# A change to a kernel

A Trainium2 kernel in raw Bass. Each change is traced through the code before it is run; then its result is given, and at the end why.

## The inputs

From the reference program:

~~~python
kernel_name = 'mk_flamingo_gated_d2_seqx_r4_7e93fa'
~~~

The reference program's inputs, by name, type and shape:

~~~text
x: float32 [4, 1024, 256]
ctx_1024: float32 [4, 154, 256]
g_xattn: float32 [2]
g_ffn: float32 [2]
L0_xattn_Wq: float32 [256, 256]
L0_xattn_bq: float32 [256]
L0_xattn_Wk: float32 [256, 256]
L0_xattn_bk: float32 [256]
L0_xattn_Wv: float32 [256, 256]
L0_xattn_bv: float32 [256]
L0_xattn_Wo: float32 [256, 256]
L0_xattn_bo: float32 [256]
L0_ffn_gate_w: float32 [256, 64]
L0_ffn_shared_gate_w: float32 [256, 1]
L0_ffn_shared_gate_up_w: float32 [256, 1024]
L0_ffn_shared_down_w: float32 [512, 256]
L0_ffn_expert_gate_up_w: float32 [64, 256, 256]
L0_ffn_expert_down_w: float32 [64, 128, 256]
L1_ffn_W_exp: float32 [256, 1024]
L1_ffn_b_exp: float32 [1024]
L1_ffn_up_weights: float32 [10, 512, 2, 2]
L1_ffn_up_bias: float32 [1024]
L1_ffn_down_weights: float32 [10, 512, 2, 2]
L1_ffn_W_con: float32 [1024, 256]
L1_ffn_b_con: float32 [256]
L1_ffn_down_bias: float32 [256]
~~~

## The kernel

This version passes the check below. Parts that the changes do not touch are left out, as marked.

~~~python
from collections import deque
from contextlib import ExitStack
import numpy as np
import concourse.bass as bass
from concourse import mybir
F32 = mybir.dt.float32
F32R = mybir.dt.float32r
BF16 = mybir.dt.bfloat16
F16 = mybir.dt.float16
I32 = mybir.dt.int32
U32 = mybir.dt.uint32
ALU = mybir.AluOpType
# ... lines 13 to 15 left out
BATCH, SEQ, DIM = 4, 1024, 256
KEYS = 154
REST = KEYS - P
HEADS = 16
HD = DIM // HEADS
PAIRS = HEADS // 2
GROUPS = HEADS // 4
TOKENS = BATCH * SEQ
TILES = TOKENS // P
HALF = 512
HT = HALF // P
HALVES = TOKENS // HALF
CD = DIM // P
STACK = 96
NK = HEADS + PAIRS
EXPERTS, TOPK, CAP = 64, 8, 128
INNER, SHARED = 128, 512
SK = SHARED // P
HID = 1024
HB = HID // P
STAGES = 10
INSIDE = 7
# ... lines 38 to 55 left out
CHUNKS = [(h, g, j) for h in range(HALVES) for g in range(GROUPS) for j in range(5)]
PRODUCTS = ((0, 0), (1, 0), (0, 1))
class Ring:
    def __init__(self, aps, full=None, free=None):
        self.aps, self.full, self.free, self.turn = list(aps), full, free, {}
    def book(self, key, count=1):
        for i in range(count):
            self.turn[key, i] = len(self.turn)
    def place(self, key, i=0):
        return self.turn[key, i] % len(self.aps)
    def lap(self, key, i=0):
        return self.turn[key, i] // len(self.aps)
    def ap(self, key, i=0):
        return self.aps[self.place(key, i)]
    def vacant(self, key, i=0):
        return self.free[self.place(key, i)], self.lap(key, i)
    def filled(self, key, i=0):
        return self.full[self.place(key, i)], self.lap(key, i) + 1
    def freed(self, key, i=0):
        return self.free[self.place(key, i)], self.lap(key, i) + 1
    def fills(self, key, i=0):
        return self.full[self.place(key, i)]
    def frees(self, key, i=0):
# ... lines 79 to 85 left out
class Stream:
    def __init__(self, plan):
        self.plan, self.steps = plan, deque()
    def add(self, name, steps):
        self.steps.extend((name, s) for s in steps)
        return name
    def step(self, n=1):
        for _ in range(n):
            if self.steps:
                self.plan.extend(self.steps.popleft()[1])
    def finish(self, name):
        while any(n == name for n, _ in self.steps):
            self.step()
    def drain(self):
        while self.steps:
# ... lines 101 to 118 stand in the diff
    keys.add("keys", keys_steps(0, ahead=1))
    queries.add("queries", query_steps(0))
# ... lines 121 to 123 left out
    while keys.steps or queries.steps:
# ... lines 125 to 130 left out
    early, late = Stream(plan), Stream(plan)
    needed, later = {}, {}
    def start(n):
        h, g, j = CHUNKS[n]
# ... lines 135 to 141 stand in the diff
                needed.setdefault(h + 1, []).append(early.add(("queries", h + 1), query_steps(h + 1)))
            if h % 2 == 0 and h + 2 < HALVES:
# ... lines 144 to 156 stand in the diff
            plan.append(("weight", n - 2))
# ... lines 158 to 167 stand in the diff
    return plan
def shared_steps(h):
    steps = [[("sh_load", 0)], [("sh_weights",), ("sh_split", 0)]] if h == 0 else []
    steps.append([("sh_up", h, 0)])
    steps += [[("sh_inner", h, k), ("sh_up", h, k + 1)] for k in range(SK - 1)]
    steps.append([("sh_inner", h, SK - 1)])
    if h + 1 < HALVES:
        steps[-4].append(("sh_load", h + 1))
        steps[-1].append(("sh_split", h + 1))
    return steps + [[("sh_down", h, two)] for two in range(HT // 2)]
def fuse_steps():
    steps = []
    for which in range(2):
        first = which * INSIDE * HB
        inside = [[("matrix", first), ("matrix", first + 1)]] + [[] for _ in range(INSIDE * HB - 1)]
        for n in range(INSIDE * HB):
            if n + 2 < INSIDE * HB:
                inside[n].append(("matrix", first + n + 2))
            inside[n].append(("inside", first + n))
# ... lines 187 to 195 left out
    plan = [("load_expert", e) for e in range(3)]
# ... lines 197 to 232 left out
def burst(h, b, peak):
    up = [("up", h, BURST * b + k) for k in range(BURST)]
    peak = peak + [None] * (4 - len(peak))
    units = [up[0], up[1], peak[0], up[2], peak[1], up[3], peak[2], ("out", h, b, 0), peak[3]]
    return [u for u in units if u]
def beside(h, c):
    units, peak = [], []
# ... lines 240 to 280 left out
def plan_last():
    plan = [("fetch", 0), ("load_k1", 0, 0), ("load_k1", 0, 1), ("load_v1", 0)]
    late = Stream(plan)
# ... lines 284 to 333 left out
    for unit in plan:
        if unit[0] in counts:
            ring.book(unit, counts[unit[0]])
def build(nc, D, out):
    ctx = ExitStack()
    with ctx:
# ... lines 340 to 345 left out
        score_bank, o_bank, o_bank1, out_bank = bank[0:5], bank[5], bank[2], bank[3:5]
        first, experts, last = plan_first(), plan_experts(), plan_last()
        norm_no = {u[1:]: i for i, u in enumerate(v for v in first + last if v[0] == "stats")}
        misc = Ring(bank[6:8], sems("misc_full", 2), sems("misc_free", 2))
        for plan in (first, experts):
# ... lines 351 to 353 left out
        late = Ring(bank[3:5], sems("late_full", 2), sems("late_free", 2))
# ... lines 355 to 363 left out
        stats = [sb(f"stats{i}", [P, HT, 6], F32) for i in range(2)]
        moments = [sb(f"moments{i}", [P, HT, 2], F32) for i in range(2)]
        vareps = [sb(f"vareps{i}", [P, HT], F32) for i in range(2)]
        rstd = [sb(f"rstd{i}", [P, HT], F32) for i in range(2)]
# ... lines 368 to 381 left out
        with ExitStack() as scope:
# ... lines 383 to 395 left out
            before = s0("mask_sums", [P, 2, EXPERTS], BF16)
            k_raw = s0("k_raw0", [STACK, NK, P], F32)
            k_stack = [s0(f"k_stack{i}", [P, NK, P], F32R) for i in range(2)]
            values = [s0(f"values{i}", [P, 2, HEADS, 32], F32) for i in range(2)]
# ... lines 400 to 402 left out
            turned = [s0(f"turned{i}", [P, GROUPS, HALF], F32) for i in range(2)]
            normed = s0("normed", [P, HT, DIM], F32)
            rows = s0("rows", [P, HT, ROW], F32)
            q_feats, row_feats = (s0(f"{n}_feats", [P, CD, HALF], F32) for n in ("q", "row"))
            att = s0("att", [P, HT, DIM], F32)
            sums = [s0(f"sums{i}", [P, HEADS], F32) for i in range(2)]
            probs = s0("probs", [P, HT, EXPERTS], F32)
            small = [s0(f"small{i}", [P, 8, HT], F32) for i in range(2)]
            top = [s0(f"top{i}", [P, HT, TOPK], F32) for i in range(2)]
# ... lines 412 to 498 left out
        sh_split, sh_mult, sh_inner_set, matrix_set, across_set = (
            sem(n) for n in ("sh_split", "sh_mult", "sh_inner_set", "matrix_set", "across_set"))
        x_first, x_att, hid_cast, con_split, out_added = (
            sem(n) for n in ("x_first", "x_att", "hid_cast", "con_split", "out_added"))
        tanh_done, keys_rounded, queries_rounded, clip_act, logged, exped, kept = (
# ... lines 504 to 507 left out
        scored, weighed, placed, turned_got, gated, downed, out_made = (
# ... lines 509 to 516 left out
        def tensor_program(T):
            def turn(kind, ring, key, src):
# ... lines 519 to 527 left out
            def key_pair(b, p):
                key = ("key_pair", b, p)
                if p == 0:
                    T.wait_ge(ctx_in, 16 * (b + 1))
                if p % 2 == 0:
                    c = 4 * b + p // 2
                    T.wait_ge(wk_in[c % 2], 16 * (c // 2 + 1))
                if misc.lap(key):
                    T.wait_ge(*misc.vacant(key))
                wk = wk_stack[(4 * b + p // 2) % 2]
                for a in range(2):
                    for c in range(CD):
                        m = T.matmul(misc.ap(key)[0:STACK, a * KEYS:(a + 1) * KEYS], wk[:, c, 2 * (p % 2) + a, :],
                                     ctx_t[:, c, 0:KEYS], start=c == 0, stop=c == CD - 1)
                m.then_inc(misc.fills(key), 1)
# ... lines 543 to 553 left out
            def turn_q(h):
                if h == 0:
                    T.wait_ge(ident_in, 16)
                turn(("q", h), misc, ("turn_q", h), normed)
            def project_q(h, mo):
                key = ("project_q", h, mo)
                if mo == 0:
                    if h == 0:
                        T.wait_ge(wq_in, 32)
                    T.wait_ge(*misc.freed(("turn_q", h), CD - 1))
                T.wait_ge(*misc.vacant(key))
                for c in range(CD):
                    m = T.matmul(misc.ap(key), wq[:, c, mo * P:(mo + 1) * P], q_feats[:, c, :],
                                 start=c == 0, stop=c == CD - 1)
                m.then_inc(misc.fills(key), 1)
            def attention_scores(n, base, size, free, q_stacks, k_stacks, row):
                h, g, j = CHUNKS[n]
                q, k, to = q_stacks[h % len(q_stacks)], k_stacks[h // 2 % 2], score_bank[n % size]
# ... lines 572 to 599 left out
            def weigh(group, part):
                if part == 0:
                    if group % (2 * GROUPS) == 0:
                        T.wait_ge(*misc.freed(("values", group // (2 * GROUPS))))
                    if group:
                        T.wait_ge(kept, group)
                attention_weigh(group, part, 0, weighted, values[group // (2 * GROUPS) % 2], weights, o_bank)
# ... lines 607 to 613 left out
            def normalize(h, t):
                turn_back(("normalize", h, t), h, t, turned[h % 2], GROUPS * (h + 1))
            def turn_att(h):
                key = ("turn_att", h)
                for c in range(CD):
                    T.wait_ge(*misc.vacant(key, c))
                    for t in range(HT):
                        if c == 0:
                            T.wait_ge(*misc.freed(("normalize", h, t)))
                        m = T.transpose(misc.ap(key, c)[:, t * P:(t + 1) * P], att[:, t, c * P:(c + 1) * P], ident[:, :])
                    m.then_inc(misc.fills(key, c), 1)
            def project_o(h, two):
                key = ("project_o", h, two)
                if two == 0:
                    if h == 0:
                        T.wait_ge(wo_in, 16)
                    T.wait_ge(*misc.freed(("turn_att", h), CD - 1))
                T.wait_ge(*misc.vacant(key))
                for i in range(2):
                    t = 2 * two + i
                    for c in range(CD):
                        m = T.matmul(misc.ap(key)[:, i * DIM:(i + 1) * DIM], row_feats[:, c, t * P:(t + 1) * P],
                                     wo[:, c, :], start=c == 0, stop=c == CD - 1)
                m.then_inc(misc.fills(key), 1)
            def turn_rows(h):
                turn(("r", h), misc, ("turn_rows", h), rows)
            def gate(h):
                key = ("gate", h)
                if h == 0:
                    T.wait_ge(gate_w_in, 16)
                T.wait_ge(*misc.freed(("turn_rows", h), CD - 1))
                T.wait_ge(*misc.vacant(key))
                for t in range(HT):
                    for c in range(CD):
                        m = T.matmul(misc.ap(key)[:, t * NL:(t + 1) * NL], row_feats[:, c, t * P:(t + 1) * P],
                                     gate_w[:, c, :], start=c == 0, stop=c == CD - 1)
                m.then_inc(misc.fills(key), 1)
            def count(h):
# ... lines 652 to 666 left out
            def sh_up(h, k):
# ... lines 668 to 816 left out
            def out_part(h, b, k):
# ... lines 818 to 821 left out
                for t in range(HT):
                    if n == 0 and t % 2 == 0:
                        T.wait_ge(*late.freed(("sh_down", HALVES - 1, t // 2)))
# ... lines 825 to 832 left out
            units = {"key_pair": key_pair, "values": project_values, "turn_q": turn_q, "project_q": project_q,
                     "scores": scores, "weigh": weigh, "normalize": normalize, "turn_att": turn_att,
                     "project_o": project_o, "turn_rows": turn_rows, "gate": gate, "count": count,
                     "sh_up": sh_up, "sh_down": sh_down, "inside": inside, "turn_up": turn_up, "place": place,
                     "tokens": list_tokens, "turn": turn_got, "gate_up": gate_up, "down": down,
                     "turn_q1": turn_q1, "peak": peak, "peaks": turn_peaks, "scores1": scores1,
                     "weigh1": weigh1, "normalize1": normalize1, "turn_f": turn_f, "up": up, "out": out_part}
            for n, plan in enumerate((first, experts, last)):
                if n:
                    T.drain().then_inc(stage_over, 1)
                    T.wait_ge(stage_over, 5 * n)
                for name, *of in plan:
                    if name in units:
                        units[name](*of)
        def scalar_program(A):
            def evacuate(ring, key, dst, i=0):
                A.wait_ge(*ring.filled(key, i))
                return A.activation(dst, ring.ap(key, i), ACT.Copy)
            def split_round(b, n, raw, stack, rows_, scale, behind):
# ... lines 852 to 869 stand in the diff
                A.wait_ge(*misc.filled(key))
                A.activation(q_stage[:, 0, mo, :], misc.ap(key), ACT.Identity,
                             bias=bq[:, mo:mo + 1]).then_inc(queries_rounded, 1)
            def clip(n):
                if n % 5 in ON_ACT:
                    if n >= 9:
                        A.wait_ge(weighed, weighed_by(n - 9))
                    A.wait_ge(scored, n + 1)
                    A.activation(weights[n % 9][:, :], score_bank[n % 5], ACT.Relu, scale=-1.0).then_inc(clip_act, 1)
            def log(n):
# ... lines 880 to 884 left out
                A.activation(weights[n % 9][:, :], weights[n % 9][:, :], ACT.Ln, bias=1.0,
                             scale=1.0 if on_act else -1.0).then_inc(logged, 1)
# ... lines 887 to 910 stand in the diff
                A.activation(small[h % 2][:, 1, :], logits[:, :, EXPERTS], ACT.Exp,
                             scale=-1.0).then_inc(misc.frees(key), 1)
            def sh_weights():
                A.wait_ge(sgu_in, 16)
                for n in range(2):
                    part = slice(n * 2 * SHARED, (n + 1) * 2 * SHARED)
                    A.activation(w_sgu[:, 0, part], staging[:, part], ACT.Copy).then_inc(sh_rounded, 1)
            def sh_split_(h):
                if h:
                    A.wait_ge(*shared_banks(h - 1).filled(("sh_up", h - 1, SK - 1), 1))
                A.wait_ge(sh_in, 16 * (h + 1))
                A.activation(sh_parts[:, 0], sh_feats[:, :], ACT.Copy).then_inc(sh_rounded, 1)
                if h == 0:
                    A.wait_ge(sd_in, 16)
                    A.activation(w_sd[:, 0], staging[:, 0:SK * DIM], ACT.Copy).then_inc(sh_rounded, 1)
            def sh_up(h, k):
                n, key = SK * h + k, ("sh_up", h, k)
                if n >= 3:
                    A.wait_ge(sh_inner_set, n - 2)
                A.wait_ge(*shared_banks(h).filled(key, 0))
                A.activation(sh_silu[n % 3][:, :], shared_banks(h).ap(key, 0), ACT.Silu).then_inc(shared_banks(h).frees(key, 0), 1)
            def sh_inner_(h, k):
                n = SK * h + k
                if h and k == 0:
                    A.wait_ge(*shared_banks(h - 1).filled(("sh_down", h - 1, 1)))
                A.wait_ge(*shared_banks(h).freed(("sh_up", h, k), 1))
                A.activation(sh_inner[:, 0, k, :], sh_silu[n % 3][:, :], ACT.Copy).then_inc(sh_rounded, 1)
# ... lines 938 to 946 left out
            def inside(n):
                key, which, k = ("inside", n), n // (INSIDE * HB), n % HB
                buf, width = (w_con, DIM) if which else (bf_u, DIM + 1)
                A.wait_ge(*fused.filled(key))
                A.activation(buf[:, k, 0:width], fused.ap(key)[:, 0:width], ACT.Copy).then_inc(fused.frees(key), 1)
            def across(n, k):
                which, s, src, dst, width = ACROSS[n]
                if n == 0 and k == 0:
                    A.wait_ge(*fused.freed(("inside", INSIDE * HB - 1)))
                    A.wait_ge(sh_split, 4)
# ... lines 957 to 972 left out
            def turn_got(e):
# ... lines 974 to 976 left out
                A.activation(got_t[e % 3][:, :, :].rearrange("p c n -> p (c n)"), bank[e % 2][:, 0:CD * P],
                             ACT.Copy).then_inc(got_turned, 1)
# ... lines 979 to 983 left out
            def key_split1(b, n):
                part = slice(n * NK // 4, (n + 1) * NK // 4)
# ... lines 986 to 988 left out
                A.activation(k1_stack[b % 2][0:ROWS1, part, :], k1_raw[n % 2][:, :, :],
                             ACT.Copy).then_inc(keys_rounded, 1)
# ... lines 991 to 995 left out
            def turn_peaks(h):
                if h:
                    A.wait_ge(max_in[(h - 1) % 2], 64 * ((h - 1) // 2 + 1))
                A.wait_ge(*wide.filled(("peaks", h)))
                A.activation(peak_t[:, 0, :], wide.ap(("peaks", h))[0:HEADS, :], ACT.Copy,
                             scale=-1.0).then_inc(peak_rounded, 1)
            def exp1(n):
                if n >= 6:
                    A.wait_ge(weighed, 2 * KEPT1 + weighed_by(n - 6))
                A.wait_ge(scored, FIRST + n + 1)
                A.activation(weights1[n % 6][:, :], score_bank[n % 2], ACT.Exp).then_inc(exped, 1)
            def weigh1(group, part):
                if part:
                    if group >= 2:
                        A.wait_ge(*wide.filled(("normalize1", (group - 2) // GROUPS, (group - 2) % GROUPS)))
                    A.wait_ge(weighed, 2 * KEPT1 + 2 * group + 2)
                    A.activation(turned1[group % 2][:, :], o_bank1, ACT.Copy).then_inc(kept, 1)
            def split_up(q):
                cols = slice(q * P, (q + 2) * P)
                if q == 0:
                    A.wait_ge(*late.freed(("sh_down", HALVES - 1, 1)))
                A.activation(up_hi[:, :, cols], w_up[:, :, cols], ACT.Copy).then_inc(w_rounded, 1)
            def split_con(q):
                A.activation(con_hi[:, q:q + 4, :], w_con[:, q:q + 4, :], ACT.Copy).then_inc(w_rounded, 1)
            def turn_f(h):
                if h:
                    A.wait_ge(*wide.filled(("up", h - 1, HB - 1)))
                for c in range(CD):
                    evacuate(wide, ("turn_f", h), feats[:, 0, c, :], c).then_inc(feats_rounded, 1)
            def up(h, k):
# ... lines 1026 to 1028 left out
                A.wait_ge(*wide.filled(key))
                A.activation(whole[n % 2][:, :], wide.ap(key), ACT.Gelu,
                             bias=hid_bias[:, k:k + 1]).then_inc(wide.frees(key), 1)
# ... lines 1032 to 1039 stand in the diff
                     "turn_q1": turn_q1, "peaks": turn_peaks, "exp1": exp1, "weigh1": weigh1,
                     "split_up": split_up, "split_con": split_con, "turn_f": turn_f, "up": up}
            for n, plan in enumerate((first, experts, last)):
                if n:
                    A.drain().then_inc(stage_over, 1)
                    A.wait_ge(stage_over, 5 * n)
                for name, *of in plan:
                    if name in units:
                        units[name](*of)
        def vector_program(V):
            own = Own()
            def norm_stats(kind, h):
                n = norm_no[kind, h]
                for t in range(HT):
                    V.bn_stats(stats[n % 2][:, t, :], x[:, HT * h + t, :]).then_inc(ln_bn, 1)
                for t in range(HT):
                    V.wait_ge(ln_bn, HT * n + t + 1)
                    m = V.bn_aggr(moments[n % 2][:, t, :], stats[n % 2][:, t, :])
                m.then_inc(ln_stats, 1)
            def stats_(kind, h):
                if kind == "q":
                    V.wait_ge(x_in[h], 16)
                elif kind == "r":
                    V.wait_ge(*misc.freed(("project_o", h, 1)))
# ... lines 1064 to 1071 left out
            def norm(kind, h):
                n = norm_no[kind, h]
                if kind == "q":
                    to = normed
                    if h:
                        V.wait_ge(*misc.filled(("turn_q", h - 1), CD - 1))
                elif kind == "r":
                    to = rows
                    if h:
                        V.wait_ge(*misc.filled(("turn_rows", h - 1), CD - 1))
                        V.wait_ge(rows_out, 16 * h)
                else:
                    to = normed1
# ... lines 1085 to 1088 left out
                    if (kind, h) != ("q1", 0):
                        V.wait_ge(*wide.filled(last_turn, CD - 1))
                V.wait_ge(ln_rstd, n + 1)
# ... lines 1092 to 1098 stand in the diff
                        V.wait_ge(keys_rounded, 4 * b)
                    else:
                        V.wait_ge(bk_in, 16)
                        V.wait_ge(pool_set, POOL_FIRST)
                view = misc.ap(key)[0:STACK, 0:2 * KEYS].rearrange("p (a k) -> p a k", a=2)
                bias = bk[:, 2 * p:2 * p + 2].unsqueeze(2)
                V.wait_ge(*misc.filled(key))
                V.tensor_tensor(k_raw[:, 2 * p:2 * p + 2, :], view[:, :, 0:P], bias.to_broadcast([STACK, 2, P]), ALU.add)
                V.tensor_tensor(k_raw[:, HEADS + p, :].rearrange("p (j k) -> p j k", k=32)[:, 2 * s:2 * s + 2, 0:REST],
                                view[:, :, P:KEYS], bias.to_broadcast([STACK, 2, REST]),
                                ALU.add).then_inc(misc.frees(key), 1)
            def split_rest(n, done, raw, stack, scale):
                part = slice(n * NK // 4, (n + 1) * NK // 4)
                V.wait_ge(keys_rounded, done)
# ... lines 1113 to 1119 stand in the diff
                if b >= 2:
                    V.wait_ge(weighed, 4 * GROUPS * (b - 1))
                if b == 0:
                    V.wait_ge(wv_in, 32)
                V.wait_ge(*misc.filled(key))
                V.tensor_tensor(to[:, 0, :, 0:HD], by(misc.ap(key)[:, 0:DIM]), by(bv[:, :]), ALU.add)
                for j in range(4):
                    r = slice(32 * j, 32 * j + REST)
# ... lines 1128 to 1134 stand in the diff
                                       q_stage[:, 0, mo, :].bitcast(F32), ALU.add,
                                       ALU.subtract).then_inc(misc.frees(key), 1)
            def clip(n):
                if n % 5 not in ON_ACT:
                    if n >= 9:
                        V.wait_ge(weighed, weighed_by(n - 9))
                    V.wait_ge(scored, n + 1)
                    V.tensor_scalar(weights[n % 9][:, :], score_bank[n % 5], 0.0, None, ALU.min).then_inc(clip_dve, 1)
            def weight(n):
# ... lines 1144 to 1150 stand in the diff
                V.wait_ge(dve_own, own.n)
# ... lines 1152 to 1169 stand in the diff
                V.tensor_reduce(s[:, 0, :], logits, AX.X, ALU.max).then_inc(dve_own, own.up())
                V.wait_ge(dve_own, own.n)
                V.tensor_tensor(probs[:, :, :], logits, s[:, 0, :].unsqueeze(2).to_broadcast([P, HT, EXPERTS]),
                                ALU.subtract).then_inc(shifted, 1)
            def top_(h):
                s, pr = small[h % 2], probs
                V.wait_ge(*misc.freed(("gate", h)))
                V.tensor_reduce(s[:, 2, :], pr[:, :, :], AX.X, ALU.add)
# ... lines 1178 to 1183 left out
                V.tensor_tensor(pr[:, :, :], pr[:, :, :], s[:, 4, :].unsqueeze(2).to_broadcast([P, HT, EXPERTS]),
                                ALU.mult).then_inc(dve_own, own.up())
                V.wait_ge(dve_own, own.n)
                for t in range(HT):
                    m = V.max(top[h % 2][:, t, :], pr[:, t, :])
                m.then_inc(dve_own, own.up())
            def pick(h):
                s, pr, tp = small[h % 2], probs, top[h % 2]
                V.wait_ge(dve_own, own.n)
                for t in range(HT):
                    V.match_replace(picked[:, t, :], tp[:, t, :], pr[:, t, :], -1.0)
# ... lines 1195 to 1200 stand in the diff
                V.wait_ge(dve_own, own.n)
# ... lines 1202 to 1208 stand in the diff
                    if t:
                        V.wait_ge(dve_own, own.n)
                    elif h:
                        V.wait_ge(summed, h)
                    m = V.tensor_tensor(new, new if t else old, masks[:, t, :], ALU.add)
# ... lines 1214 to 1219 stand in the diff
                                       ALU.add).then_inc(misc.frees(key), 1)
                V.wait_ge(*misc.freed(key))
# ... lines 1222 to 1233 left out
            def sh_weights():
                for n in range(2):
                    part = slice(n * 2 * SHARED, (n + 1) * 2 * SHARED)
                    V.wait_ge(sh_rounded, n + 1)
                    V.tensor_tensor(w_sgu[:, 1, part], staging[:, part], w_sgu[:, 0, part].bitcast(F32),
                                    ALU.subtract).then_inc(sh_split, 1)
            def sh_split_(h):
                V.wait_ge(sh_rounded, 3 if h == 0 else SH_ROUNDED(h, 0))
                V.tensor_tensor(sh_parts[:, 1], sh_feats[:, :], sh_parts[:, 0].bitcast(F32),
                                ALU.subtract).then_inc(sh_split, 1)
                if h == 0:
                    V.wait_ge(sh_rounded, 4)
                    V.tensor_tensor(w_sd[:, 1], staging[:, 0:SK * DIM], w_sd[:, 0].bitcast(F32),
                                    ALU.subtract).then_inc(sh_split, 1)
            def sh_up(h, k):
                n, key = SK * h + k, ("sh_up", h, k)
                V.wait_ge(*shared_banks(h).freed(key, 0))
                V.wait_ge(*shared_banks(h).filled(key, 1))
# ... lines 1252 to 1258 left out
            def sh_down(h, two):
                key = ("sh_down", h, two)
                V.wait_ge(*shared_banks(h).filled(key))
# ... lines 1262 to 1349 left out
            def key_split1(b, n):
                part = slice(n * NK // 4, (n + 1) * NK // 4)
# ... lines 1352 to 1360 left out
            def peak(h, t, two):
                key = ("peak", h, t, two)
                for i in range(2):
                    p = 2 * two + i
                    view = wide.ap(key, i)[:, 0:2 * KEYS].rearrange("p (a k) -> p a k", a=2)
                    V.wait_ge(*wide.filled(key, i))
# ... lines 1367 to 1373 left out
            def normalize1(h, g):
                key, to = ("normalize1", h, g), att1[g % 2]
# ... lines 1376 to 1378 left out
                V.wait_ge(*wide.filled(key))
# ... lines 1380 to 1408 left out
            def out_add(h, b, k):
                if k == BURST - 1:
# ... lines 1411 to 1414 left out
                    for two in range(HT // 2):
                        xs = x[:, HT * h + 2 * two:HT * h + 2 * two + 2, :].rearrange("p i f -> p (i f)")
                        if b:
# ... lines 1418 to 1427 stand in the diff
                     "key_split1": key_split1, "turn_q1": turn_q1, "peak": peak, "peaks": turn_peaks,
                     "normalize1": normalize1, "split_up": split_up, "split_con": split_con,
                     "turn_f": turn_f, "up": up, "out": out_add}
            for n, plan in enumerate((first, experts, last)):
                if n:
                    V.drain().then_inc(stage_over, 1)
                    V.wait_ge(stage_over, 5 * n)
                for name, *of in plan:
                    if name in units:
                        units[name](*of)
        def gpsimd_program(G):
# ... lines 1439 to 1448 left out
            def norm_rstd(kind, h):
# ... lines 1450 to 1456 left out
                G.tensor_tensor(rstd[n % 2][:, :], vareps[n % 2][:, :], half_pow[:, :], ALU.pow).then_inc(ln_rstd, 1)
            def bias_x(h):
# ... lines 1459 to 1506 left out
            G.memset(before[:, :, :], 0.0).then_inc(pool_set, set_.up())
# ... lines 1508 to 1510 left out
            units = {"rstd": norm_rstd, "bias_x": bias_x, "load_rest": scale_bias, "gather": gather, "down": scatter,
                     "add_experts": add_experts, "bias_out": bias_out, "up": hidden_rest, "clear_v1": clear_v1}
            for n, plan in enumerate((first, experts, last)):
                if n:
                    for i in range(SUMS if n == 2 else 0):
                        G.wait_ge(scattered[i], 16 * (EXPERTS // SUMS))
                    G.drain().then_inc(stage_over, 1)
# ... lines 1518 to 1523 left out
        def sync_program(S):
            def load_wk(c):
                if c >= 2:
                    S.wait_ge(*misc.filled(("key_pair", (c - 2) // 4, 2 * ((c - 2) % 4) + 1)))
# ... lines 1528 to 1530 left out
            def load_keys(b):
                if b:
                    S.wait_ge(*misc.filled(("values", b - 1)))
# ... lines 1534 to 1536 left out
            def key_pair(b, p):
                if p in (1, 3):
                    load_wk(4 * b + p // 2 + 2)
# ... lines 1540 to 1546 left out
            def send(stage, stack, landed):
                hi, st = stage[:, :, :, :].bitcast(F32), stack[:, :, :].bitcast(F32)
                for r in range(4):
                    for part, row in ((0, 0), (0, 32), (1, 64)):
                        S.dma_start(st[row:row + 32, r::4, :], hi[32 * r:32 * r + 32, part, :, :]).then_inc(landed, 16)
            def send_q(h):
                if h >= 2:
                    S.wait_ge(scored, PER_HALF * (h - 1))
                S.wait_ge(*misc.freed(("project_q", h, CD - 1)))
                send(q_stage, q_stack[h % 2], q_in[h % 2])
# ... lines 1557 to 1563 stand in the diff
            def clear_sums(n):
                if n == 0:
# ... lines 1566 to 1573 left out
            def sh_load(h):
                if h:
                    S.wait_ge(sh_split, 3 + h if h > 1 else 3)
                S.dma_start(sh_feats[:, :], feats_dram[h]).then_inc(sh_in, 16)
            def sh_weights():
                S.wait_ge(sh_split, 2)
                S.dma_start(staging[:, 0:SK * DIM], D["w_sd"]).then_inc(sd_in, 16)
            def load_con():
                S.wait_ge(*fused.filled(("turn_up", 2 * CD - 1)))
# ... lines 1583 to 1598 left out
            def load_k1(b, n):
                if 4 * b + n >= 2:
                    S.wait_ge(keys_split, 16 + 4 * b + n - 1)
                part = slice(n * NK // 4, (n + 1) * NK // 4)
                S.dma_start(k1_raw[n % 2][:, :, :], D["k1"][b][:, part, :]).then_inc(k1_in[n % 2], 16)
            def load_v1(b):
                if b >= 2:
                    S.wait_ge(weighed, 2 * KEPT1 + 4 * GROUPS * (b - 1))
                else:
                    S.wait_ge(pool_set, POOL_FIRST + 1 + VALUES_SET // 2 * (b + 1))
                src, to = D["ctx"][b], values1[b % 2]
                S.dma_start(to[:, 0, :, 0:HD], src[0:P].rearrange("k (h d) -> k h d", d=HD)).then_inc(v1_in[b % 2], 16)
                rest = src[P:KEYS].rearrange("k (g j d) -> k g j d", j=4, d=HD)
                for j in range(4):
                    S.dma_start(to[32 * j:32 * j + REST, 1, j::4, 0:HD], rest[:, :, j, :]).then_inc(v1_in[b % 2], 16)
# ... lines 1614 to 1624 left out
            def send_out(h, b, k):
                if b and k == BURST - 1:
                    for two in range(HT // 2):
                        tiles = slice(HT * h + 2 * two, HT * h + 2 * two + 2)
                        S.wait_ge(out_added, 4 * h + 2 + two + 1)
# ... lines 1630 to 1632 left out
            S.dma_start(gates[:, :], D["gates"]).then_inc(gates_in, 16)
            S.dma_start(wq[:, :, :], D["wq"]).then_inc(wq_in, 16)
# ... lines 1635 to 1641 stand in the diff
            for n, plan in enumerate((first, experts, last)):
                if n == 1:
# ... lines 1644 to 1646 left out
                if n:
                    S.drain().then_inc(stage_over, 1)
                    S.wait_ge(stage_over, 5 * n)
                if n == 1:
                    for name, to, landed in (
# ... lines 1652 to 1657 left out
                        S.dma_start(to, D[name]).then_inc(landed, 16)
                for name, *of in plan:
                    if name in units:
# ... lines 1661 to 1776 left out
~~~

## The check

Each version is built for the chip and then run in the instruction-level simulator with its race detector on. The run must end, and the outputs must be finite and agree with the reference within bounds. A version can fail by a data race, a semaphore race, a deadlock, NaN or inf, wrong values, a read of memory that it has not written, or a refusal by the build. The simulator fills memory that was never written with NaN and refuses most reads of bytes that still belong to an earlier tile. The race detector takes semaphore waits and drains, with what follows from them, as order. Queue order serves between TensorE's matmuls and transposes, except in the row-tile case below; on another engine it does not order a compute instruction's write after an earlier compute instruction's read, whatever the distance. It also counts as data races, when nothing orders them, two engines on one PSUM bank and 32-partition quadrant, reads included; two matmuls from different row tiles of one tiling mode into one bank and quadrant; and two Pool instructions in which different Q7 cores both read or both write the same 16 partitions, the cores being counted from each operand's start partition. A wait on an engine's compute instruction covers its earlier compute instructions. Most reads of SBUF or PSUM bytes last written under another tensor's name are refused, padding included.

## Change 1, to the kernel above

~~~diff
--- before.py
+++ after.py
@@ -101,18 +101,25 @@
             self.step()
 def norm_steps(kind, h):
     return [[("stats", kind, h)], [("rstd", kind, h)], [("norm", kind, h)]]
+def staggered(first, then):
+    return [a + b for a, b in zip(first + [[]], [[]] + then)]
 def keys_steps(b, ahead=4):
     steps = [[("load_keys", b)]] + [[] for _ in range(ahead - 1)]
-    steps += [[("key_pair", b, p)] for p in range(PAIRS)]
-    return steps + [[("key_split", b, n)] for n in range(4)] + [[], [("values", b)]]
+    steps += staggered([[("key_pair", b, p)] for p in range(PAIRS)], [[("key_add", b, p)] for p in range(PAIRS)])
+    steps += staggered([[("key_round", b, n)] for n in range(4)], [[("key_rest", b, n)] for n in range(4)])
+    return steps + [[("values", b)], [("set_values", b)]]
 def query_steps(h):
-    steps = norm_steps("q", h) + [[("bias_x", h)], [("turn_q", h)]]
-    return steps + [[("project_q", h, mo)] for mo in range(CD)] + [[("send_q", h)]]
+    steps = [[("stats", "q", h), ("rstd", "q", h)], [("norm", "q", h)], [("bias_x", h), ("turn_q", h)],
+             [("q_feats", h)], [("project_q", h, 0)], [("q_round", h, 0), ("q_rest", h, 0), ("project_q", h, 1)],
+             [("q_round", h, 1), ("q_rest", h, 1)]]
+    return steps + [[("send_q", h)]]
 def after_steps(h):
-    steps = [[("normalize", h, t)] for t in range(HT)] + [[("turn_att", h)]]
-    steps += [[("project_o", h, two)] for two in range(HT // 2)]
-    steps += norm_steps("r", h) + [[("turn_rows", h)], [("gate", h)], [("top", h)], [("pick", h)]]
-    return steps + [[], [], [("count", h)]]
+    turn, divide = [("normalize", h, t) for t in range(HT)], [("divide", h, t) for t in range(HT)]
+    return [turn[0:2], divide[0:2] + turn[2:4], divide[2:4], [("turn_att", h)], [("att_feats", h)],
+            [("project_o", h, 0), ("project_o", h, 1)], [("x_add", h, 0), ("x_add", h, 1)],
+            [("stats", "r", h), ("rstd", "r", h)], [("norm", "r", h)], [("turn_rows", h)], [("row_feats", h)],
+            [("gate", h)], [("shift", h), ("gate_exp", h)], [("top", h)], [("pick", h)], [("pick_rows", h)],
+            [("count", h)], [("position", h)]]
 def plan_first():
     plan = []
     keys, queries = Stream(plan), Stream(plan)
@@ -135,7 +142,6 @@
         if (g, j) == (0, 0):
             for name in needed.pop(h, []):
                 early.finish(name)
-            late.drain()
             if 1 <= h <= 3 * SUMS:
                 plan.append(("clear_sums", h - 1))
             if h + 1 < HALVES:
@@ -144,13 +150,13 @@
                 needed[h + 2] = [early.add(("keys", h), keys_steps(h // 2 + 1))]
         plan.append(("scores", n))
     start(0)
-    for n in range(len(CHUNKS) + 4):
+    for n in range(len(CHUNKS) + 5):
         if 0 <= n - 1 < len(CHUNKS):
             plan.append(("log", n - 1))
         if n < len(CHUNKS):
             plan.append(("clip", n))
             if CHUNKS[n][2] == 4:
-                later[n + 2], later[n + 3] = (n // 5, 0), (n // 5, 1)
+                later[n + 2], later[n + 3], later[n + 4] = (("weigh", n // 5, 0), ("weigh", n // 5, 1), ("keep", n // 5))
         if 0 <= n - 1 < len(CHUNKS):
             plan.append(("exp", n - 1))
         if 0 <= n - 2 < len(CHUNKS):
@@ -158,10 +164,10 @@
         if n + 1 < len(CHUNKS):
             start(n + 1)
         if n in later:
-            group, part = later.pop(n)
-            plan.append(("weigh", group, part))
-            if part == 1 and group % GROUPS == GROUPS - 1:
-                late.add("after", after_steps(group // GROUPS))
+            unit = later.pop(n)
+            plan.append(unit)
+            if unit[0] == "keep" and unit[1] % GROUPS == GROUPS - 1:
+                late.add("after", after_steps(unit[1] // GROUPS))
         early.step()
         late.step()
     late.drain()
@@ -852,18 +858,18 @@
                 part = slice(n * NK // 4, (n + 1) * NK // 4)
                 A.activation(stack[0:rows_, part, :], raw[0:rows_, part, :], ACT.Copy,
                              scale=scale).then_inc(keys_rounded, 1)
-            def key_split(b, n):
+            def key_round(b, n):
                 if n == 0:
                     A.wait_ge(*misc.freed(("key_pair", b, PAIRS - 1)))
                     if b >= 2:
                         A.wait_ge(scored, 2 * PER_HALF * (b - 1))
                 split_round(b, n, k_raw, k_stack[b % 2], STACK, 0.25, 0)
-            def turn_q(h):
+            def q_feats_(h):
                 if h:
                     A.wait_ge(*misc.filled(("project_q", h - 1, CD - 1)))
                 for c in range(CD):
                     evacuate(misc, ("turn_q", h), q_feats[:, c, :], c).then_inc(misc.frees(("turn_q", h), c), 1)
-            def project_q(h, mo):
+            def q_round(h, mo):
                 key = ("project_q", h, mo)
                 if h and mo == 0:
                     A.wait_ge(q_in[(h - 1) % 2], 192 * ((h - 1) // 2 + 1))
@@ -887,24 +893,23 @@
             def exp(n):
                 A.wait_ge(logged, n + 1)
                 A.activation(weights[n % 9][:, :], weights[n % 9][:, :], ACT.Exp, scale=-1.0).then_inc(exped, 1)
-            def weigh(group, part):
-                if part:
-                    h, g = group // GROUPS, group % GROUPS
-                    if g == 0 and h >= 2:
-                        A.wait_ge(*misc.filled(("normalize", h - 2, HT - 1)))
-                    A.wait_ge(weighed, 2 * group + 2)
-                    A.activation(turned[h % 2][:, g, :], o_bank, ACT.Copy).then_inc(kept, 1)
-            def turn_att(h):
+            def keep(group):
+                h, g = group // GROUPS, group % GROUPS
+                if g == 0 and h >= 2:
+                    A.wait_ge(*misc.filled(("normalize", h - 2, HT - 1)))
+                A.wait_ge(weighed, 2 * group + 2)
+                A.activation(turned[h % 2][:, g, :], o_bank, ACT.Copy).then_inc(kept, 1)
+            def att_feats(h):
                 if h:
                     A.wait_ge(*misc.filled(("gate", h - 1)))
                     A.wait_ge(feats_out, 16 * h)
                 for c in range(CD):
                     evacuate(misc, ("turn_att", h), row_feats[:, c, :], c).then_inc(misc.frees(("turn_att", h), c), 1)
-            def turn_rows(h):
+            def row_feats_(h):
                 A.wait_ge(*misc.filled(("project_o", h, 1)))
                 for c in range(CD):
                     evacuate(misc, ("turn_rows", h), row_feats[:, c, :], c).then_inc(misc.frees(("turn_rows", h), c), 1)
-            def gate(h):
+            def gate_exp(h):
                 key, logits = ("gate", h), misc.ap(("gate", h))[:, 0:HT * NL].rearrange("p (t n) -> p t n", n=NL)
                 A.wait_ge(shifted, h + 1)
                 A.activation(probs[:, :, :], probs[:, :, :], ACT.Exp)
@@ -1032,8 +1037,8 @@
             A.wait_ge(gates_in, 16)
             A.activation(tg[:, :], gates[:, :], ACT.Tanh).then_inc(tanh_done, 1)
             A.preload_act_table_set("natural_log_exp_and_others")
-            units = {"key_split": key_split, "turn_q": turn_q, "project_q": project_q, "clip": clip, "log": log,
-                     "exp": exp, "weigh": weigh, "turn_att": turn_att, "turn_rows": turn_rows, "gate": gate,
+            units = {"key_round": key_round, "q_feats": q_feats_, "q_round": q_round, "clip": clip, "log": log,
+                     "exp": exp, "keep": keep, "att_feats": att_feats, "row_feats": row_feats_, "gate_exp": gate_exp,
                      "sh_weights": sh_weights, "sh_split": sh_split_, "sh_up": sh_up, "sh_inner": sh_inner_,
                      "matrix": stage_matrix, "inside": inside, "across": across, "turn_up": turn_up,
                      "hots": hots, "turn": turn_got, "gate_up": gate_up, "key_split1": key_split1,
@@ -1092,7 +1097,7 @@
                 for t in range(HT):
                     V.tensor_scalar(to[:, t, 0:DIM], x[:, HT * h + t, :], moments[n % 2][:, t, 0:1],
                                     rstd[n % 2][:, t:t + 1], ALU.subtract, ALU.mult).then_inc(ln_normed, 1)
-            def key_pair(b, p):
+            def key_add(b, p):
                 key, s = ("key_pair", b, p), p % 2
                 if p == 0:
                     if b:
@@ -1113,7 +1118,7 @@
                 V.scalar_tensor_tensor(stack[32:64, part, :], raw[32:64, part, :], scale,
                                        stack[32:64, part, :].bitcast(F32), ALU.mult,
                                        ALU.subtract).then_inc(keys_split, 1)
-            def key_split(b, n):
+            def key_rest(b, n):
                 split_rest(n, 4 * b + n + 1, k_raw, k_stack[b % 2], 0.25)
             def set_values(b):
                 key, to, by = ("values", b), values[b % 2], lambda v: v.rearrange("p (h d) -> p h d", d=HD)
@@ -1128,7 +1133,7 @@
                     m = V.tensor_tensor(to[r, 1, j::4, 0:HD], by(misc.ap(key)[r, DIM:2 * DIM])[:, j::4, :],
                                         by(bv[r, :])[:, j::4, :], ALU.add)
                 m.then_inc(misc.frees(key), 1)
-            def project_q(h, mo):
+            def q_rest(h, mo):
                 key = ("project_q", h, mo)
                 V.wait_ge(queries_rounded, CD * h + mo + 1)
                 V.scalar_tensor_tensor(q_stage[:, 1, mo, :], misc.ap(key), bq[:, mo:mo + 1],
@@ -1144,7 +1149,7 @@
                 V.wait_ge(exped, n + 1)
                 V.scalar_tensor_tensor(weights[n % 9][:, :], score_bank[n % 5], 1.0, weights[n % 9][:, :], ALU.add,
                                        ALU.max).then_inc(weighted, 1)
-            def divide(key, s, to):
+            def divide_by_sums(key, s, to):
                 view = misc.ap(key).rearrange("p (h w) -> p h w", w=32)
                 V.wait_ge(*misc.filled(key))
                 V.reciprocal(s[:, :], view[:, :, HD]).then_inc(dve_own, own.up())
@@ -1152,18 +1157,18 @@
                 V.tensor_tensor(to.rearrange("p (h d) -> p h d", d=HD), view[:, :, 0:HD],
                                 s[:, :].unsqueeze(2).to_broadcast([P, HEADS, HD]),
                                 ALU.mult).then_inc(misc.frees(key), 1)
-            def normalize(h, t):
+            def divide(h, t):
                 if t == 0 and h:
                     V.wait_ge(*misc.filled(("turn_att", h - 1), CD - 1))
-                divide(("normalize", h, t), sums[t % 2], att[:, t, :])
-            def project_o(h, two):
+                divide_by_sums(("normalize", h, t), sums[t % 2], att[:, t, :])
+            def x_add(h, two):
                 key = ("project_o", h, two)
                 if two == 0:
                     V.wait_ge(x_biased, h + 1)
                 xs = x[:, HT * h + 2 * two:HT * h + 2 * two + 2, :].rearrange("p i f -> p (i f)")
                 V.wait_ge(*misc.filled(key))
                 V.scalar_tensor_tensor(xs, misc.ap(key), tg[:, 0:1], xs, ALU.mult, ALU.add).then_inc(misc.frees(key), 1)
-            def gate(h):
+            def shift(h):
                 key, s = ("gate", h), small[h % 2]
                 logits = misc.ap(key)[:, 0:HT * NL].rearrange("p (t n) -> p t n", n=NL)[:, :, 0:EXPERTS]
                 V.wait_ge(*misc.filled(key))
@@ -1195,6 +1200,8 @@
                 V.tensor_reduce(s[:, 6, :], tp[:, :, :], AX.X, ALU.add).then_inc(dve_own, own.up())
                 V.wait_ge(dve_own, own.n)
                 V.tensor_scalar(masks[:, :, :], picked[:, :, :], 0.0, None, ALU.is_lt).then_inc(masked, 1)
+            def pick_rows(h):
+                s, pr = small[h % 2], probs
                 V.reciprocal(s[:, 7, :], s[:, 6, :]).then_inc(dve_own, own.up())
                 V.wait_ge(dve_own, own.n)
                 V.tensor_scalar(s[:, 7, :], s[:, 7, :], tg[:, 1:2], None, ALU.mult).then_inc(dve_own, own.up())
@@ -1202,7 +1209,7 @@
                 V.tensor_tensor(rows[:, :, DIM:ROW], pr[:, :, :], s[:, 7, :].unsqueeze(2).to_broadcast([P, HT, EXPERTS]),
                                 ALU.mult).then_inc(rows_set, 1)
             def count(h):
-                key, old, new = ("count", h), before[:, h % 2, :], before[:, (h + 1) % 2, :]
+                old, new = before[:, h % 2, :], before[:, (h + 1) % 2, :]
                 if h == 0:
                     V.wait_ge(masked, 1)
                 for t in range(HT):
@@ -1214,6 +1221,8 @@
                     if t < HT - 1:
                         m.then_inc(dve_own, own.up())
                 m.then_inc(summed, 1)
+            def position(h):
+                key = ("count", h)
                 counts = misc.ap(key)[:, 0:HT * EXPERTS].rearrange("p (t n) -> p t n", n=EXPERTS)
                 V.wait_ge(*misc.filled(key))
                 V.scalar_tensor_tensor(picked[:, :, :], masks[:, :, :], -FAR, counts, ALU.mult,
@@ -1418,10 +1427,10 @@
                             V.wait_ge(out_added, 2 * n - 1 + two)
                         V.scalar_tensor_tensor(xs, out_bank[two], tg[:, 3:4], xs, ALU.mult,
                                                ALU.add).then_inc(out_added, 1)
-            units = {"stats": stats_, "norm": norm, "key_pair": key_pair, "key_split": key_split,
-                     "values": set_values, "project_q": project_q, "clip": clip, "weight": weight,
-                     "normalize": normalize, "project_o": project_o, "gate": gate, "top": top_, "pick": pick,
-                     "count": count, "sh_weights": sh_weights, "sh_split": sh_split_, "sh_up": sh_up,
+            units = {"stats": stats_, "norm": norm, "key_add": key_add, "key_rest": key_rest,
+                     "set_values": set_values, "q_rest": q_rest, "clip": clip, "weight": weight,
+                     "divide": divide, "x_add": x_add, "shift": shift, "top": top_, "pick": pick,
+                     "pick_rows": pick_rows, "count": count, "position": position, "sh_weights": sh_weights, "sh_split": sh_split_, "sh_up": sh_up,
                      "sh_inner": sh_inner_, "sh_down": sh_down, "matrix": stage_matrix, "across": across,
                      "hid_bias": set_hid_bias, "out_bias": set_out_bias, "hots": hots, "lists": set_lists,
                      "tokens": set_tokens, "gate_up": gate_up, "down": down, "add_experts": add_experts,
@@ -1557,7 +1566,7 @@
             def gate(h):
                 S.wait_ge(*misc.freed(("turn_rows", h), CD - 1))
                 S.dma_start(feats_dram[h].rearrange("p (c n) -> p c n", c=CD), row_feats[:, :, :]).then_inc(feats_out, 16)
-            def pick(h):
+            def pick_rows(h):
                 S.wait_ge(rows_set, h + 1)
                 S.dma_start(rows_dram[HALF * h:HALF * (h + 1), :].rearrange("(t p) n -> p t n", p=P),
                             rows[:, :, :]).then_inc(rows_out, 16)
@@ -1635,7 +1644,7 @@
             S.dma_start(bq[:, :], D["bq"]).then_inc(wq_in, 16)
             S.dma_start(bk[:, :], D["bk"]).then_inc(bk_in, 16)
             units = {"load_x": load_x, "load_keys": load_keys, "key_pair": key_pair, "load_rest": load_rest,
-                     "send_q": send_q, "gate": gate, "pick": pick, "clear_sums": clear_sums,
+                     "send_q": send_q, "gate": gate, "pick_rows": pick_rows, "clear_sums": clear_sums,
                      "load_expert": load_expert, "sh_load": sh_load, "sh_weights": sh_weights,
                      "hid_bias": load_con, "lists": send_lists, "fetch": fetch, "load_k1": load_k1,
                      "load_v1": load_v1, "send_q1": send_q1, "peaks": turn_peaks, "out": send_out}
~~~

### Trace

1. The diff, hunk by hunk.
 - Plan helpers: `staggered` is added. Keys, query and after steps are rebuilt so that a consumer unit stands one step after its producer, touching misc banks 6 and 7.
 - `start`: `late.drain()` is removed.
 - Main loop: it runs to `len(CHUNKS) + 5`, and `later` carries weigh 0, weigh 1 and keep.
 - Scalar: `key_round`, `q_feats`, `q_round`, `keep`, `att_feats`, `row_feats` and `gate_exp` are renamed bodies.
 - Vector: `key_add`, `key_rest`, `q_rest`, `divide`, `x_add` and `shift` are renames. `pick` splits off `pick_rows` (small, probs, rows). `count` splits off `position` (misc, masks, picked).
 - Sync: `pick` becomes `pick_rows`.

2. Names. Each new unit needs an entry on its engine. Scalar has all seven. Vector has `key_add`, `key_rest`, `set_values`, `q_rest`, `divide`, `x_add`, `shift`, `pick_rows` and `position`. Sync keeps `gate` and gains `pick_rows`. TensorE names are unchanged, so ring bookings still follow TensorE units. `pick_rows` redefines `s` and `pr`; `position` redefines `key`. The tail of `position` is left out, so use of other locals there cannot be read.

3. The loop end. The last chunk is 159, so keep lands at n=163 and the range reaches 164. For group k the entries are 5k+6, 5k+7, 5k+8 and the next group's begin at 5k+11, so no key collides. The final `late.drain()` empties the rest.

4. Does removing `late.drain()` let two after-streams mix? `after_steps(h)` has 18 steps. keep(4h+3) is at n=20h+23 and `late.step()` follows in that iteration, so the steps occupy 20h+23 to 20h+40. The next set starts at 20h+43. The streams stay sequential.

5. Does early work still meet its deadline? For even h, from n=20h-1: queries(h+1) 8 steps, then keys 4+9+5+2=20, to n=20h+26, then queries(h+2) 8 steps to 20h+34. Half h+2 starts in iteration 20h+39, and `early.finish` remains. Stats order must match norm order for `ln_normed`: q(h+1) at 20h-1 with norm at 20h; r(h-1) at 20h+10 and 20h+11; q(h+2) at 20h+27 and 28; r(h) at 20h+30 and 31. No pair is interleaved, so the two-deep stats, moments and rstd buffers alternate safely.

6. Can the two-bank misc ring deadlock, now that releases come a step later? In one iteration TensorE runs scores(n+1), weigh, the early unit E, then the late unit L. Worst shape: E is `key_pair p` on bank 0, L is `turn_att` on banks 1 and 0. Its c=1 part waits for `key_add p`, in the next iteration's early step. Before that VectorE has clip(n+1), needing scores(n+1), already issued ahead of L, and weight(n-1). Neither needs L's matmuls. `key_pair p+1` then takes bank 1 and waits for ScalarE `att_feats` in the following late step. ScalarE before it has log, clip, exp and possibly keep, whose weigh stood an iteration earlier. No cycle forms.

7. Mixed steps. `divide[0:2] + turn[2:4]`: divide 0 and 1 read banks filled a step earlier, and precede normalize 2 and 3. With a `key_pair` beside it: kp p bank 0, normalize 0 bank 1, normalize 1 bank 0 after key_add p; kp p+1 bank 1 after divide 0; normalize 2 bank 0 after divide 1; normalize 3 bank 1 after key_add p+1 in the next iteration. VectorE reaches that without needing normalize 3. `q_round, q_rest, project_q 1` consumes project_q 0 first. The two `project_o` units take both banks; `x_add` frees them, and the early VectorE unit before it reads only an older fill. No late step has a unit on another engine awaiting a TensorE unit of the same step.

8. The opening. The stepping loop's body is left out; with alternate single steps, kp0 bank 0, kp1 bank 1, kp2 bank 0, turn_q banks 1 and 0, awaiting key_add 1 and key_add 2, on VectorE with nothing of turn_q before them. kp3 awaits `q_feats`. It proceeds.

9. Is keep, one unit later, still ahead of the next use of `o_bank`? weigh(group, 0) does `T.wait_ge(kept, group)` three iterations after keep. `turned[h % 2]` is guarded by the filled wait of normalize h-2, long issued. The last keep precedes the first normalize in plan, and that has its kept count 4(h+1).

10. Split `pick`: can the masks be read early by `count` when h>0, where no `masked` wait stands? `pick_rows` follows the masks write, its reciprocal increments `dve_own`, and VectorE waits on it; a wait on an engine's compute instruction covers its earlier compute instructions. The DRAIN alone would not suffice, as the Trainium skill's VectorE page says of same-engine reads after writes, but this is a semaphore wait. `s[:, 6, :]` was already awaited in `pick`. Sync waits `rows_set`, h+1, after the rows write.

11. Split `count`: V count(h) overwrites `before[(h+1)%2]`, which TensorE may read in count(h-1). `position(h-1)` waits `misc.filled(("count", h-1))` and stands before count(h) in sequential steps. The same wait protects `masks` against pick(h). `picked` is read by the mask write, and the `dve_own` waits in pick_rows and count cover that read before `position` writes it.

12. Same-engine reuse between interleaved units. `sums[t % 2]` is rewritten two divides later; the intervening divide's own wait covers the old read. shift(h+1) rewrites probs after pick_rows(h) read it; count's `dve_own` waits come later and cover it. `own.n` may include increments from other units, which only makes a wait stronger.

13. PSUM sharing. The Trainium skill's PSUM page makes two engines on one bank and quadrant a collision, reads included. The gate bank is read by VectorE shift, then ScalarE after `shifted`, h+1. project_q is read by ScalarE, then by VectorE after `queries_rounded`. Both pairs are ordered, and the freeing increment is on the second reader.

14. row_feats: att_feats(h) waits for gate(h-1) filled and `feats_out`; row_feats(h) waits for project_o(h,1); Sync's gate waits for freed turn_rows, made a step earlier. att: divide at t=0 waits for turn_att(h-1). normed and rows keep their waits in `norm`.

15. Weighing: no fault appears. The riskiest change is the later freeing of the two misc banks across interleaved streams, closed by each release standing one step on with no intervening dependence on the blocked TensorE unit. What remains is hidden lines in `position` and the opening loop. The forecast is a pass.

Verdict before the run: it passes the check (chance of passing: 87 in 100).

### Result

The version passed the check. It also gave the right result on a Trainium2 chip.

## Why change 1 passed

A near version deadlocked:

~~~text
DeadlockException: Deadlock detected!
simulate(): machine quiescent with 55 timeline(s) still parked — deadlock:
  core 0 I-11285: parked on SemWait { wait: SyncWait { sync_type: semaphore, id: 100, ant_name: Some("misc_full0"), wait_mode: sem_ge_imm, wait_value: Some(24), wait_reg: None }, receive_overhead_ns: 7 }
  core 0 I-15033: parked on SemWait { wait: SyncWait { sync_type: semaphore, id: 190, ant_name: Some("ln_stats"), wait_mode: sem_ge_imm, wait_value: Some(6), wait_reg: None }, receive_overhead_ns: 35 }
[cut]
~~~

From that version to this one:

~~~diff
--- before.py
+++ after.py
@@ -111,6 +111,6 @@
 def query_steps(h):
     steps = [[("stats", "q", h), ("rstd", "q", h)], [("norm", "q", h)], [("bias_x", h), ("turn_q", h)],
-             [("q_feats", h)], [("project_q", h, 0)], [("q_round", h, 0), ("project_q", h, 1)],
-             [("q_rest", h, 0), ("q_round", h, 1)], [("q_rest", h, 1)]]
+             [("q_feats", h)], [("project_q", h, 0)], [("q_round", h, 0), ("q_rest", h, 0), ("project_q", h, 1)],
+             [("q_round", h, 1), ("q_rest", h, 1)]]
     return steps + [[("send_q", h)]]
 def after_steps(h):
@@ -119,5 +119,5 @@
             [("project_o", h, 0), ("project_o", h, 1)], [("x_add", h, 0), ("x_add", h, 1)],
             [("stats", "r", h), ("rstd", "r", h)], [("norm", "r", h)], [("turn_rows", h)], [("row_feats", h)],
-            [("gate", h)], [("shift", h)], [("gate_exp", h)], [("top", h)], [("pick", h)], [("pick_rows", h)],
+            [("gate", h)], [("shift", h), ("gate_exp", h)], [("top", h)], [("pick", h)], [("pick_rows", h)],
             [("count", h)], [("position", h)]]
 def plan_first():
~~~

TensorE has two misc banks, so a bank's release must stand, on its own engine, before that engine's next dependence on the blocked unit. The place that the message points to is `("project_q", h, 0)` beside `normalize`.

For h=3, taking printed steps and bookings, iteration 43 issues project_q 0 (booking 44, bank 0), normalize 0 (45, bank 1) and normalize 1 (46, bank 0). Normalize 1 must wait for the increment in `q_rest(3, 0)`. In the passing plan `("q_round", h, 0), ("q_rest", h, 0), ("project_q", h, 1)` puts that in iteration 44's early step, ahead of the late `divide[0:2]`. It needs only q_round, so bank 0 frees.

The near version put q_rest 0 one step later, iteration 45. VectorE then met divide(1, 1) first. It waits for normalize 1, TensorE waits for q_rest 0, and q_rest 0 stands behind the divide on VectorE. Normalize 1 is lap 23, hence `misc_full0` with wait value 24, exactly the message. `ln_stats` 6 fits r1, whose statistics stand behind that divide; likely GpSimd's rstd. The message names no engine: the first pairing rests on the recounted 24, which only `divide(1, 1)` awaits on that semaphore, and the pairing with GpSimd is likely. The rule comes from the code's ring waits plus in-order engine programs.

The gate edit likewise releases its bank one step after `gate`; no run isolates it.

The trace in hindsight. The forecast was right, and step 15's reason is the right one: "each release standing one step on". The critical overlap, however, was never traced. Step 7 treats project_q without the neighbouring normalize units. Its own case, "With a `key_pair` beside it", does not occur either: for even h from 2 the neighbouring normalize units stand at 20h+3 and 20h+4 and at 20h+23 and 20h+24, outside the key_pair steps at 20h+11 to 20h+18, and for h=0 the key_pair steps are 12 to 19 and the first normalize is at 23.

Step 6 is false: "Worst shape: E is `key_pair p` on bank 0, L is `turn_att`". In the main loop, for even h from 2, key_pair runs at 20h+11 to 20h+18 and turn_att at 20h+6, so they do not meet; project_q 0 beside normalize 0 and 1 is tighter.

Step 5 is false for h=0: "q(h+1) at 20h-1" gives -1, but the first early step is iteration 0, and q2 starts at 28, not 27.

Step 8 rested on a left-out loop and step 2 on the unseen tail of `position`. The pass settles both for this version.

To carry over. When a unit plan is restaggered over a two-bank ring, book the slots of both streams where they overlap, and check that each release precedes, on its own engine, any wait for the unit that needs that slot.
